# A change to a kernel

A Trainium2 kernel in raw Bass. Each change is traced through the code before it is run; then its result is given, and at the end why.

## The inputs

The reference program's inputs, by name, type and shape:

~~~text
L0_attn_x: float32 [8, 256, 128]
L0_attn_w_qkv: float32 [128, 384]
L0_attn_w_out: float32 [128, 128]
L0_attn_b_out: float32 [128]
L0_attn_void_q: float32 [1, 16, 1, 8]
L0_attn_void_k: float32 [1, 16, 1, 8]
L0_attn_void_v: float32 [1, 16, 1, 8]
L0_attn_attention_trace: float32 [16, 1, 1]
L0_attn_temperature_factor: float32 [16, 1, 1]
L0_ffn_Wqkv: float32 [6, 128, 3072]
L0_ffn_q_scale: float32 [6, 64]
L0_ffn_k_scale: float32 [6, 64]
L0_ffn_Wo: float32 [6, 1024, 128]
L0_ffn_ln_g: float32 [6, 128]
L0_ffn_ln_b: float32 [6, 128]
L0_ffn_W1: float32 [6, 128, 682]
L0_ffn_b1: float32 [6, 682]
L0_ffn_W2: float32 [6, 341, 128]
L0_ffn_b2: float32 [6, 128]
~~~

## The kernel

This version passes the check below. Parts that the changes do not touch are left out, as marked.

~~~python
from contextlib import ExitStack
import numpy as np
import concourse.bass as bass
from concourse import mybir
F32 = mybir.dt.float32
F32R = mybir.dt.float32r
BF16 = mybir.dt.bfloat16
ALU = mybir.AluOpType
ACT = mybir.ActivationFunctionType
AX_X = mybir.AxisListType.X
P = 128
B, N, D = 8, 256, 128
TT = N // P
# ... lines 14 to 17 left out
DEPTH, H, DH, WIN = 6, 16, 64, 32
INNER = H * DH
NG = 4
HG = H // NG
# ... lines 22 to 24 left out
ITERS = DEPTH * B
FI = int(D * 4 * 2 / 3)
FCH = [(0, 128), (128, 128), (256, FI - 256)]
QKV = 3 * INNER
PIECE = QKV // B
LN_EXP = "natural_log_exp_and_others"
NORM_G = 2.0 ** 10
NVEC = 9
def shape_constants():
# ... lines 34 to 40 left out
    scale = base[None, :] ** power[:, None]
    scale = np.concatenate([scale, scale], -1)
# ... lines 43 to 66 left out
def bass_dual_attention(nc: bass.Bass, A: dict, out: bass.AP):
    with ExitStack() as ctx:
        def sb(name, shape, dt=F32):
            return ctx.enter_context(nc.sbuf_tensor(name, shape, dt))
        PS = ctx.enter_context(nc.psum_tensor("PS", [P, 8, 512], F32))
# ... lines 72 to 76 left out
        mean_mat = sb("mean_mat", [P, P])
        rot = sb("rot", [P, DEPTH * 2 * TT * 2 * DH])
        vec_all = sb("vec_all", [P, DEPTH * NVEC])
        vec = sb("vec", [P, NVEC])
        x_tok = sb("x_tok", [P, TILES * D])
        xT = sb("xT", [P, B * (N + 1)])
        stat = sb("stat", [P, 4, TILES])
        wg = sb("wg", [P, 3 * D])
        wgo = sb("wgo", [P, D])
        bo = sb("bo", [P, D])
        temp = sb("temp", [GH, 6])
# ... lines 88 to 102 stand in the diff
        xh = sb("xh", [P, N], F32R)
        xl = sb("xl", [P, N], F32R)
        rmx = sb("rmx", [P, 2, TT * HG])
        rsum = sb("rsum", [P, 2, TT * HG])
        rinv = sb("rinv", [P, 2, TT * HG])
        ss = sb("ss", [P, 16])
        ssm = sb("ssm", [P, 2, 16])
        ssl = sb("ssl", [P, 2, 16])
        guess = sb("guess", [P, 2, 16])
        one_half = sb("one_half", [P, 16])
        newton = sb("newton", [P, 3, 16])
        rn = sb("rn", [P, 2, 16])
# ... lines 115 to 124 stand in the diff
        hT = sb("hT", [P, 3, N])
        arena = sb("arena", [P, 17280])
        taken = [0]
# ... lines 128 to 143 left out
        sq = part(1024)
# ... lines 145 to 150 left out
        pr = part(1024).rearrange("p (u h t k) -> p u h t k", u=2, t=TT, h=HG)
        pT0 = part(HG * (P + WIN)).rearrange("p (h n) -> p h n", h=HG)
        pT1 = part(HG * P).rearrange("p (h n) -> p h n", h=HG)
        oT = part(2048).rearrange("p (c n) -> p c n", c=2 * NG)
        hg = part(3 * 512).rearrange("p (c n) -> p c n", c=3)
# ... lines 156 to 165 left out
        S = {n: ctx.enter_context(nc.semaphore(n)) for n in names}
        block = ctx.enter_context(nc.Block())
        def unit(i, g, back=0):
            return i + (g - back) // NG, (g - back) % NG
        def done(i, g, back=0):
            return i * NG + (g - back + 1)
        def live(i):
            return not isinstance(i, int) or 0 <= i < ITERS
        def layer_of(i):
            if isinstance(i, int):
                return i // B
            return nc.s_assert_within(i >> 3, 0, DEPTH - 1, skip_runtime_bounds_check_because="iterations end before ITERS")
        def wait(eng, name, value):
# ... lines 179 to 191 stand in the diff
            return b * GU + (c - back + 1)
        def glive(b):
            return not isinstance(b, int) or 0 <= b < B
        def gsweep(eng, body):
            body(0)
            body(1)
            with eng.Fori(2, B) as b:
                body(b)
            body(B)
        def state(rows, b, shift):
            return xT[rows, bass.ds(b * (N + 1) + 1 - shift, N)]
        lower, upper = slice(0, D // 2), slice(D // 2, D)
        @block.sync
        def _(sp):
# ... lines 206 to 219 left out
            sp.dma_start(voidv[:, :, 0:GD], vv_src.to_broadcast([P, GH, GD])).then_inc(S["ld_gw"], 16)
            sp.dma_start(bo[:, :], A["L0_attn_b_out"].rearrange("(a d) -> a d", a=1).to_broadcast([P, D])).then_inc(S["ld_gw"], 16)
# ... lines 222 to 252 left out
            for l in range(1, DEPTH):
                c = (l + 1) % 2 * QKV
                sp.wait_ge(S["ld_raw"], 16 * (l + 1))
                sp.wait_ge(S["split_lo"], 1 + B * (l - 1))
                sp.dma_start(w_raw[:, c:c + QKV], A["L0_ffn_Wqkv"][(l + 1) % DEPTH]).then_inc(S["ld_raw"], 16)
                sp.wait_ge(S["f_y"], B * l)
                load_wo(l)
                sp.wait_ge(S["f_hg"], 3 * B * l)
                load_w1(l)
                sp.wait_ge(S["f_y2"], B * l)
# ... lines 263 to 269 left out
        def _(pool):
            pool.memset(vec_all[:, :], 0.0).then_inc(S["vec_clear"], 1)
# ... lines 272 to 282 left out
            for u in range(2):
                last = pool.tensor_tensor(gkz3[:, u * GH:(u + 1) * GH, N], head_col[:, :],
                                          voidk[:, 0:1].to_broadcast([P, GH]), ALU.mult)
            last.then_inc(S["voidk_set"], 1)
            def spread_keys(b):
                pool.wait_ge(S["g_k"], b + 1)
                wait(pool, "g_s", (b - 1) * GU)
                u = b & 1
# ... lines 291 to 297 stand in the diff
            def g_body(b):
                for c in range(GU):
                    j, cj = gunit(b, c, 1)
                    if glive(j):
# ... lines 302 to 304 left out
                        pool.tensor_copy(gpv[:, bass.ds((j & 1) * (TT * GH) + t * GH + h0, 2)], gp[:, cj % 4, :, N]).then_inc(S["g_void"], 1)
# ... lines 306 to 320 left out
            pool.wait_ge(S["g_res"], B)
            pool.wait_ge(S["g_void"], GU * B)
# ... lines 323 to 325 left out
            def body(i):
                for g in range(NG):
                    j, gj = unit(i, g, 2)
                    if live(j):
                        k = gj % 2
                        p2 = pr[:, k].rearrange("p h t k -> p (h t) k")
                        pool.wait_ge(S["inv_set"], done(i, g, 2))
                        pool.tensor_tensor(p2, p2, rinv[:, k, :].unsqueeze(2).to_broadcast([P, TT * HG, 2 * WIN]),
                                           ALU.mult).then_inc(S["pn_set"], 1)
                    if live(i):
                        k = g % 2
                        pool.wait_ge(S["t2_set"], done(i, g))
                        pool.tensor_tensor(t1[:, k, :], t1[:, k, :], t2, ALU.add).then_inc(S["add_set"], 1)
                        pool.wait_ge(S["ssm_set"], done(i, g))
                        pool.wait_ge(S["guess_set"], done(i, g))
                        pool.tensor_tensor(newton[:, 0, :], guess[:, k, :], guess[:, k, :], ALU.mult).then_inc(S["nw1_set"], 1)
                        pool.wait_ge(S["nw1_set"], done(i, g))
                        pool.tensor_tensor(newton[:, 1, :], newton[:, 0, :], ssm[:, k, :], ALU.mult).then_inc(S["nw2_set"], 1)
                        pool.wait_ge(S["nw2_set"], done(i, g))
                        pool.tensor_tensor(newton[:, 2, :], newton[:, 1, :], one_half[:, :], ALU.add).then_inc(S["nw3_set"], 1)
                        pool.wait_ge(S["nw3_set"], done(i, g))
                        pool.tensor_tensor(rn[:, k, :], newton[:, 2, :], guess[:, k, :], ALU.mult).then_inc(S["rn_set"], 1)
                        pool.wait_ge(S["add_set"], done(i, g))
                        pool.wait_ge(S["rn_set"], done(i, g))
                        wait(pool, "tk_mm", done(i, g, 2))
                        pool.tensor_tensor(
                            qn[:, k, :].rearrange("p (u d) -> p u d", d=DH), t1[:, k, :].rearrange("p (u d) -> p u d", d=DH),
                            rn[:, k, :].unsqueeze(2).to_broadcast([P, 16, DH]), ALU.mult).then_inc(S["qn_set"], 1)
                    if g == 2 and live(i):
                        c0 = (((i >> 3) + 1) & 1) * QKV + (i & 7) * PIECE
                        pool.wait_ge(S["split_hi"], i + 2)
                        pool.tensor_tensor(wl_flat[:, bass.ds(c0, PIECE)], w_raw[:, bass.ds(c0, PIECE)],
                                           wh_flat[:, bass.ds(c0, PIECE)].bitcast(F32), ALU.subtract).then_inc(S["split_lo"], 1)
            sweep(pool, body)
        @block.scalar
        def _(act):
            act.preload_act_table_set(LN_EXP)
            act.wait_ge(S["ln_step"], 3)
            act.activation(sq_tok, xc_tok, ACT.Square).then_inc(S["ln_sq"], 1)
            act.wait_ge(S["ln_step"], 6)
            act.activation(stat[:, 1, :], stat[:, 3, :], ACT.Ln).then_inc(S["ln_guess"], 1)
            act.wait_ge(S["ln_guess"], 1)
            act.activation(stat[:, 0, :], stat[:, 1, :], ACT.Exp, scale=-0.5).then_inc(S["ln_guess"], 1)
            act.wait_ge(S["ld_raw"], 16)
            act.activation(wh_flat[:, 0:QKV], w_raw[:, 0:QKV], ACT.Copy).then_inc(S["split_hi"], 1)
            act.wait_ge(S["zeroed"], 1)
            xT3 = xT[:, :].rearrange("p (b n) -> p b n", b=B)
            for b in range(B):
                act.wait_ge(S["xn_t"], b // 2 + 1)
                act.activation(xT3[:, b, 1:], PS[:, b // 2, (b % 2) * N:(b % 2 + 1) * N], ACT.Copy).then_inc(S["state_set"], 1)
# ... lines 376 to 391 stand in the diff
                        if isinstance(b, int) and b == 0:
                            act.wait_ge(S["ones_set"], 1)
                        act.activation(gv[:, :, :, 0:GD], PS[:, 7, 0:N].rearrange("p (t h d) -> p t h d", t=TT, h=GH), ACT.Copy).then_inc(S["g_v"], 1)
                    j, cj = gunit(b, c, 1)
                    if glive(j):
                        act.wait_ge(S["g_sub"], gdone(b, c, 1))
                        act.activation(gp[:, cj % 4], gp[:, cj % 4], ACT.Exp).then_inc(S["g_exp"], 1)
                    j, cj = gunit(b, c, 2)
                    if glive(j):
                        act.wait_ge(S["g_pt"], gdone(b, c, 2))
                        wait(act, "g_o", gdone(b, c, 4))
                        act.activation(gpT[:, cj % 2], PS[:, 4, :], ACT.Copy).then_inc(S["g_pT"], 1)
                    j, cj = gunit(b, c, 3)
                    if glive(j) and cj % 4 == 3:
                        n = cj // 4
                        act.wait_ge(S["g_o"], gdone(b, c, 3))
                        wait(act, "g_tok", 4 * j + n - 1)
# ... lines 409 to 415 stand in the diff
            g_body(1)
            with act.Fori(2, B - 1) as b:
                g_body(b)
            g_body(B - 1, more=False)
            g_body(B)
            def lead_state(i):
                b = i & (B - 1)
                act.activation(xh[lower, :], state(lower, b, 0), ACT.Copy)
                act.activation(xh[upper, :], state(upper, b, 1), ACT.Copy).then_inc(S["xh_set"], 1)
            lead_state(0)
# ... lines 426 to 437 stand in the diff
                        act.wait_ge(S["f_ln"], i - 1)
                        act.activation(rs[:, :], rs[:, :], ACT.Exp, scale=-0.5).then_inc(S["f_guess"], 1)
# ... lines 440 to 451 stand in the diff
                        act.activation(v[:, g].rearrange("p t n -> p (t n)"), PS[:, 2, :], ACT.Copy).then_inc(S["v_set"], 1)
                    j, gj = unit(i, g, 1)
                    if live(j):
                        k = gj % 2
                        act.wait_ge(S["tq_mm"], done(i, g, 1))
                        wait(act, "s_mm", done(i, g, 3))
                        act.activation(qT[:, k].rearrange("p a n -> p (a n)"), PS[:, 3, :], ACT.Copy).then_inc(S["qT_set"], 1)
                        act.wait_ge(S["tk_mm"], done(i, g, 1))
# ... lines 460 to 474 stand in the diff
                        lead_state(i + 1)
                    j, gj = unit(i, g, 2)
                    if live(j):
                        act.wait_ge(S["pt_mm"], done(i, g, 2))
                        wait(act, "o_mm", done(i, g, 3))
                        src = PS[:, 6, :].rearrange("p (h n) -> p h n", h=HG)
                        for t in range(TT):
                            dst = (pT0, pT1)[t]
                            for w in range(NW):
                                k0, s0, q0 = (w - 1) * WIN, t * 2 * WIN, w * WIN
                                if w == 0:
                                    moves = [(s0 + WIN, WIN, dst, 0, 0)] + [(s0, WIN, pT0, P - WIN, P)] * t
                                elif k0 % (2 * WIN) == 0:
                                    moves = [(s0, 2 * WIN, dst, k0, q0)]
                                else:
                                    moves = [(s0, WIN, dst, k0, q0), (s0 + WIN, WIN, dst, k0 + WIN, q0)]
# ... lines 491 to 501 stand in the diff
                        if gj == 0:
                            wait(act, "f_y", j)
                        act.activation(oT[:, 2 * gj:2 * gj + 2, :].rearrange("p c n -> p (c n)"), PS[:, 2, :], ACT.Copy).then_inc(S["o_set"], 1)
                    if g == 1 and live(i):
# ... lines 506 to 511 stand in the diff
            dve.wait_ge(S["ld_gw"], 16 * 7)
            dve.tensor_scalar(temp[:, 3:4], temp[:, 0:1], -1.0, None, ALU.mult).then_inc(S["temp_set"], 1)
            dve.wait_ge(S["temp_set"], 1)
            dve.tensor_tensor(temp[:, 2:3], temp[:, 0:1], temp[:, 3:4], ALU.max).then_inc(S["temp_set"], 1)
            dve.wait_ge(S["temp_set"], 2)
            dve.tensor_tensor(temp[:, 3:4], temp[:, 2:3], temp[:, 1:2], ALU.mult).then_inc(S["temp_set"], 1)
            dve.wait_ge(S["temp_set"], 3)
            dve.tensor_scalar(temp[:, 4:5], temp[:, 3:4], 1.0, 1.0, ALU.add, ALU.max).then_inc(S["temp_set"], 1)
            dve.wait_ge(S["temp_set"], 4)
            dve.reciprocal(temp[:, 5:6], temp[:, 4:5]).then_inc(S["temp_set"], 1)
# ... lines 522 to 524 left out
            dve.tensor_reduce(stat[:, 0, :], x3, AX_X, ALU.add).then_inc(S["ln_step"], 1)
            dve.wait_ge(S["ln_step"], 1)
            dve.tensor_scalar(stat[:, 1, :], stat[:, 0, :], 1.0 / D, None, ALU.mult).then_inc(S["ln_step"], 1)
            dve.wait_ge(S["ln_step"], 2)
            dve.tensor_tensor(xc3, x3, stat[:, 1, :].unsqueeze(2).to_broadcast([P, TILES, D]), ALU.subtract).then_inc(S["ln_step"], 1)
            dve.tensor_tensor(x3, x3, bo[:, :].unsqueeze(1).to_broadcast([P, TILES, D]), ALU.add).then_inc(S["ln_step"], 1)
            dve.wait_ge(S["ln_sq"], 1)
            dve.tensor_reduce(stat[:, 2, :], sq_tok.rearrange("p (a d) -> p a d", d=D), AX_X, ALU.add).then_inc(S["ln_step"], 1)
            dve.wait_ge(S["ln_step"], 5)
            dve.tensor_scalar(stat[:, 3, :], stat[:, 2, :], 1.0 / D, 1e-5, ALU.mult, ALU.add).then_inc(S["ln_step"], 1)
            dve.wait_ge(S["ln_guess"], 2)
            dve.scalar_tensor_tensor(out=stat[:, 1, :], in0=stat[:, 0, :], scalar=-0.5, in1=stat[:, 0, :], op0=ALU.mult, op1=ALU.mult).then_inc(S["ln_step"], 1)
            dve.wait_ge(S["ln_step"], 7)
            dve.tensor_tensor(stat[:, 2, :], stat[:, 1, :], stat[:, 3, :], ALU.mult).then_inc(S["ln_step"], 1)
            dve.wait_ge(S["ln_step"], 8)
            dve.scalar_tensor_tensor(out=stat[:, 1, :], in0=stat[:, 2, :], scalar=1.5, in1=stat[:, 0, :], op0=ALU.add, op1=ALU.mult).then_inc(S["ln_step"], 1)
            dve.wait_ge(S["ln_step"], 9)
            dve.tensor_tensor(xc3, xc3, stat[:, 1, :].unsqueeze(2).to_broadcast([P, TILES, D]), ALU.mult).then_inc(S["ln_step"], 1)
            dve.wait_ge(S["spread_mm"], 1)
            dve.tensor_scalar(qscale[:, :], PS[:, 7, 0:1], float(D) ** -0.5, None, ALU.mult).then_inc(S["qscale_set"], 1)
# ... lines 545 to 549 left out
            def g_body(b):
                for c in range(GU):
# ... lines 552 to 569 left out
                    if c == 5 and glive(b - 1):
# ... lines 571 to 573 left out
                        dve.tensor_tensor(
                            gacc.rearrange("p (t h) d -> p t h d", t=TT),
                            void.rearrange("p (t h) -> p t h", t=TT).unsqueeze(3).to_broadcast([P, TT, GH, GD + 1]),
                            voidv[:, :, :].unsqueeze(1).to_broadcast([P, TT, GH, GD + 1]), ALU.mult).then_inc(S["g_num"], 1)
                        dve.wait_ge(S["g_num"], b)
                        dve.wait_ge(S["g_tokev"], 4 * b)
                        dve.tensor_tensor(gacc[:, :, :], gacc[:, :, :], gtok[:, :, :], ALU.add).then_inc(S["g_acc"], 1)
                        dve.wait_ge(S["g_acc"], b)
                        dve.reciprocal(gden[:, :], gacc[:, :, GD]).then_inc(S["g_den"], 1)
                        dve.wait_ge(S["g_den"], b)
                        wait(dve, "g_attT_mm", b - 1)
                        dve.tensor_tensor(gatt[:, :, :].rearrange("p t (h d) -> p (t h) d", h=GH), gacc[:, :, 0:GD],
                                          gden[:, :].unsqueeze(2).to_broadcast([P, TT * GH, GD]), ALU.mult).then_inc(S["g_att"], 1)
                    if c == 8 and glive(b - 1):
                        rows = x_tok[:, bass.ds((b - 1) * (TT * D), TT * D)]
                        dve.wait_ge(S["g_y"], b)
                        dve.tensor_tensor(rows, rows, PS[:, 7, 0:N], ALU.add).then_inc(S["g_res"], 1)
            gsweep(dve, g_body)
            def trail_state(i):
                b = i & (B - 1)
                dve.wait_ge(S["xh_set"], i + 1)
                dve.tensor_tensor(xl[lower, :], state(lower, b, 0), xh[lower, :].bitcast(F32), ALU.subtract)
                dve.tensor_tensor(xl[upper, :], state(upper, b, 1), xh[upper, :].bitcast(F32), ALU.subtract).then_inc(S["xl_set"], 1)
# ... lines 597 to 656 stand in the diff
                        cos = rot[:, bass.ds(layer * (2 * ROT), ROT)].rearrange("p (u d) -> p u d", d=DH)
                        sin = rot[:, bass.ds(layer * (2 * ROT) + ROT, ROT)].rearrange("p (u d) -> p u d", d=DH)
                        t4 = t1[:, k].rearrange("p (u h d) -> p u h d", u=4, h=HG)
                        for t in range(TT):
                            dve.wait_ge(S["sq_set"], TT * (done(i, g) - 1) + t + 1)
# ... lines 662 to 683 stand in the diff
                        for lo, hi in ((0, hd), (hd, 0)):
# ... lines 685 to 708 stand in the diff
                rows = x_tok[:, 4 * q * D:4 * (q + 1) * D]
                dve.tensor_tensor(rows, rows, PS[:, q, :], ALU.add).then_inc(S["o_add"], 1)
        @block.tensor
        def _(pe):
# ... lines 713 to 722 left out
            def g_keys(b):
                pe.matmul(misc, wg[:, D:2 * D], state(slice(0, P), b, 0), start=True, stop=True).then_inc(S["g_k_mm"], 1)
            pe.wait_ge(S["state_set"], B)
# ... lines 726 to 728 left out
            def g_body(b, more=True):
                for c in range(GU):
                    if glive(b) and c == 0:
                        wait(pe, "g_k", b + 1)
                        pe.matmul(misc, wg[:, 0:D], state(slice(0, P), b, 0), start=True, stop=True).then_inc(S["g_q_mm"], 1)
                        pe.wait_ge(S["g_q"], b + 1)
# ... lines 735 to 789 left out
                    if c == 7 and glive(b - 1):
                        pe.wait_ge(S["g_attT"], b)
# ... lines 792 to 805 left out
            def body(i):
                for g in range(NG):
                    if live(i):
                        if g == 0:
                            pe.wait_ge(S["xl_set"], i + 1)
                            pe.wait_ge(S["split_lo"], 1 + (i >> 3) * B)
                        if isinstance(i, int) and i == 0 and g == 0:
                            pe.wait_ge(S["g_res"], B)
                            pe.wait_ge(S["g_void"], GU * B)
                        u = (i >> 3) & 1
                        parts = ((xh, wh), (xh, wl), (xl, wh))
                        wait(pe, "t2_set", done(i, g, 1))
                        for t in range(TT):
# ... lines 819 to 825 stand in the diff
                            for n, (x, w) in enumerate(parts):
                                last = pe.matmul(PS[:, 2, t * GC:(t + 1) * GC], x[:, t * P:(t + 1) * P], w[:, bass.ds(u, 1), 2, g * GC:(g + 1) * GC].squeeze(1),
                                                 start=(n == 0), stop=(n == 2))
                        last.then_inc(S["s_v"], 1)
                    j, gj = unit(i, g, 1)
                    if live(j):
                        k = gj % 2
                        pe.wait_ge(S["qn_set"], done(i, g, 1))
                        for q, (free, mm) in enumerate((("qT_set", "tq_mm"), ("kz_set", "tk_mm"))):
                            wait(pe, free, done(i, g, 2))
                            for a in range(PR):
                                for t in range(TT):
# ... lines 838 to 852 stand in the diff
                        pe.wait_ge(S["pn_set"], done(i, g, 2))
                        wait(pe, "pT_set", done(i, g, 3))
# ... lines 855 to 860 stand in the diff
                        pe.wait_ge(S["qT_set"], done(i, g, 1))
                        pe.wait_ge(S["kz_set"], done(i, g, 1))
                        wait(pe, "sub_set", done(i, g, 2))
                        scores = PS[:, 5, :].rearrange("p (h t k) -> p h t k", h=HG, t=TT)
# ... lines 865 to 871 left out
                        last.then_inc(S["s_mm"], 1)
                    j, gj = unit(i, g, 2)
                    if live(j):
# ... lines 875 to 877 left out
                        wait(pe, "o_set", done(i, g, 3))
                        for a in range(PR):
                            for t, q0, probs in ((0, 0, pT0), (1, P, pT1)):
                                for e in range(2):
                                    h = 2 * a + e
                                    n = probs.shape[2]
                                    last = pe.matmul(PS[e * DH:(e + 1) * DH, 2, a * N + q0:a * N + q0 + n],
                                                     v[:, gj, t, h * DH:(h + 1) * DH], probs[:, h, :],
# ... lines 886 to 911 stand in the diff
                pe.wait_ge(S["ld_w1"], 16 * ((f >> 3) + 1))
                wait(pe, "f_hgc", 3 * f + c)
                for half in range(2):
                    w0 = half * FI + c0
                    last = pe.matmul(PS[0:n, 7, half * N:(half + 1) * N], w1[:, w0:w0 + n], xn[:, :], start=True, stop=True)
                last.then_inc(S["f_hg"], 1)
            sweep(pe, body)
            pe.wait_ge(S["state_set"], B + ITERS)
# ... lines 920 to 942 left out
~~~

## The check

Each version is built for the chip and then run in the instruction-level simulator with its race detector on. The run must end, and the outputs must be finite and agree with the reference within bounds. A version can fail by a data race, a semaphore race, a deadlock, NaN or inf, wrong values, a read of memory that it has not written, or a refusal by the build. The simulator fills memory that was never written with NaN and refuses most reads of bytes that still belong to an earlier tile.

## Change 1, to the kernel above

~~~diff
--- before.py
+++ after.py
@@ -88,15 +88,13 @@
         qscale = sb("qscale", [P, 1])
         voidk = sb("voidk", [P, 1])
         voidv = sb("voidv", [P, GH, GD + 1])
-        gq = sb("gq", [P, N])
-        gk = sb("gk", [P, N])
-        xg = sb("xg", [P, N])
+        shared = sb("shared", [P, 4, N])
+        gq, gk, xg, gattT = (shared[:, k, :] for k in range(4))
         gv = sb("gv", [P, TT, GH, 32])
         gmx = sb("gmx", [P, 2, 2])
         gpv = sb("gpv", [P, 2 * TT * GH])
         gden = sb("gden", [P, TT * GH])
         gatt = sb("gatt", [P, TT, D])
-        gattT = sb("gattT", [P, N])
         w_raw = sb("w_raw", [P, 2 * QKV])
         wh = sb("wh", [P, 2, 3, INNER], F32R)
         wl = sb("wl", [P, 2, 3, INNER], F32R)
@@ -115,10 +113,9 @@
         wo = sb("wo", [P, INNER // P, D])
         w1 = sb("w1", [P, 2 * FI])
         w2 = sb("w2", [P, 3, D])
-        x1 = sb("x1", [P, N])
+        x1 = shared[:, 0:2, :]
+        xc, xc2 = shared[:, 2, :], shared[:, 3, :]
         xs2 = sb("xs2", [P, N])
-        xc = sb("xc", [P, N])
-        xc2 = sb("xc2", [P, N])
         var = sb("var", [P, N])
         rs = sb("rs", [P, N])
         xn = sb("xn", [P, N])
@@ -179,13 +176,12 @@
             if not isinstance(value, int) or value > 0:
                 eng.wait_ge(S[name], value)
         def sweep(eng, body):
-            body(0)
-            body(1)
-            body(2)
-            with eng.Fori(3, ITERS) as i:
+            for i in range(4):
                 body(i)
-            body(ITERS)
-            body(ITERS + 1)
+            with eng.Fori(4, ITERS) as i:
+                body(i)
+            for i in range(ITERS, ITERS + 3):
+                body(i)
         def gunit(b, c, back=0):
             return b + (c - back) // GU, (c - back) % GU
         def gdone(b, c, back=0):
@@ -291,7 +287,7 @@
                 for h0 in range(0, GH, 4):
                     dst = gkz[:, bass.ds(u * (GH * NK) + h0 * NK, 4 * NK)].rearrange("p (h k) -> p h k", h=4)
                     last = pool.tensor_tensor(
-                        dst[:, :, 0:N], gk[:, :].unsqueeze(1).to_broadcast([P, 4, N]),
+                        dst[:, :, 0:N], gk.unsqueeze(1).to_broadcast([P, 4, N]),
                         head_col[:, h0:h0 + 4].unsqueeze(2).to_broadcast([P, 4, N]), ALU.mult)
                 last.then_inc(S["g_kz"], 1)
             spread_keys(0)
@@ -376,16 +372,16 @@
             def take_keys(b):
                 act.wait_ge(S["g_k_mm"], b + 1)
                 wait(act, "g_kz", b)
-                act.activation(gk[:, :], PS[:, 7, 0:N], ACT.Copy).then_inc(S["g_k"], 1)
+                act.activation(gk, PS[:, 7, 0:N], ACT.Copy).then_inc(S["g_k"], 1)
             take_keys(0)
             def g_body(b, more=True):
                 for c in range(GU):
                     if glive(b) and c == 0:
                         act.wait_ge(S["g_q_mm"], b + 1)
                         act.wait_ge(S["qscale_set"], 1)
-                        act.activation(gq[:, :], PS[:, 7, 0:N], ACT.Copy, scale=qscale[:, 0:1]).then_inc(S["g_q"], 1)
+                        act.activation(gq, PS[:, 7, 0:N], ACT.Copy, scale=qscale[:, 0:1]).then_inc(S["g_q"], 1)
                         wait(act, "g_v_mm", b)
-                        act.activation(xg[:, :], state(slice(0, P), b, 0), ACT.Copy).then_inc(S["g_x"], 1)
+                        act.activation(xg, state(slice(0, P), b, 0), ACT.Copy).then_inc(S["g_x"], 1)
                     if glive(b) and c == 3:
                         act.wait_ge(S["g_v_mm"], b + 1)
                         wait(act, "g_o", b * GU)
@@ -409,7 +405,7 @@
                         act.activation(goT[:, n % 2, :], PS[:, 5, 0:N], ACT.Copy).then_inc(S["g_oT"], 1)
                     if c == 6 and glive(b - 1):
                         act.wait_ge(S["g_attT_mm"], b)
-                        act.activation(gattT[:, :], PS[:, 7, 0:N], ACT.Copy).then_inc(S["g_attT"], 1)
+                        act.activation(gattT, PS[:, 7, 0:N], ACT.Copy).then_inc(S["g_attT"], 1)
                     if c == 9 and glive(b) and more:
                         take_keys(b + 1)
             g_body(0)
@@ -426,12 +422,6 @@
             act.wait_ge(S["cleared"], 1)
             def body(i):
                 for g in range(NG):
-                    j, gj = unit(i, g, 2)
-                    if live(j):
-                        k = gj % 2
-                        act.wait_ge(S["sub_set"], done(i, g, 2))
-                        act.activation(pr[:, k].rearrange("p h t k -> p (h t k)"), pr[:, k].rearrange("p h t k -> p (h t k)"),
-                                       ACT.Exp).then_inc(S["exp_set"], 1)
                     if g == 0 and live(i - 2):
                         act.wait_ge(S["f_ve"], i - 1)
                         act.activation(rs[:, :], var[:, :], ACT.Ln).then_inc(S["f_ln"], 1)
@@ -440,12 +430,13 @@
                     if g == 3 and live(i - 1):
                         act.wait_ge(S["f_x1"], i)
                         wait(act, "f_xc", i - 1)
-                        act.activation(xs2[lower, :], x1[lower, :], ACT.Copy)
-                        act.activation(xs2[upper, 1:], x1[upper, 0:N - 1], ACT.Copy).then_inc(S["f_xs2"], 1)
+                        own = bass.ds((i - 1) & 1, 1)
+                        act.activation(xs2[lower, :], x1[lower, own].squeeze(1), ACT.Copy)
+                        act.activation(xs2[upper, 1:], x1[upper, own, 0:N - 1].squeeze(1), ACT.Copy).then_inc(S["f_xs2"], 1)
                     if live(i):
-                        act.wait_ge(S["s_qk"], done(i, g))
                         wait(act, "ss_set", done(i, g, 1))
                         for t in range(TT):
+                            act.wait_ge(S["s_qk"], TT * (done(i, g) - 1) + t + 1)
                             act.activation(sq[:, t * 512:(t + 1) * 512], PS[:, t, :], ACT.Square).then_inc(S["sq_set"], 1)
                         act.wait_ge(S["s_v"], done(i, g))
                         wait(act, "o_mm", done(i, g, 4))
@@ -460,15 +451,6 @@
                         kt = PS[:, 4, :].rearrange("p (a n) -> p a n", a=PR)
                         act.activation(kz[0:DH, k, :, 0, WIN:], kt[0:DH], ACT.Copy)
                         act.activation(kz[DH:P, k, :, 1, WIN:], kt[DH:P], ACT.Copy).then_inc(S["kz_set"], 1)
-                    if live(i):
-                        act.wait_ge(S["ssm_set"], done(i, g))
-                        act.activation(ssl[:, g % 2, :], ssm[:, g % 2, :], ACT.Ln, scale=-2.0).then_inc(S["ssl_set"], 1)
-                        act.wait_ge(S["ssl_set"], done(i, g))
-                        wait(act, "rn_set", done(i, g, 2))
-                        act.activation(guess[:, g % 2, :], ssl[:, g % 2, :], ACT.Exp, scale=-0.5).then_inc(S["guess_set"], 1)
-                    if g == 3 and live(i - 1):
-                        act.wait_ge(S["f_xc"], i)
-                        act.activation(xc2[:, :], xc[:, :], ACT.Square).then_inc(S["f_sq"], 1)
                     if g == 3 and (not isinstance(i, int) or i + 1 < ITERS) and live(i):
                         act.wait_ge(S["s_v"], done(i, 3))
                         act.wait_ge(S["state_set"], i + 2)
@@ -491,11 +473,21 @@
                                 for r, n, to, d0, c0 in moves:
                                     last = act.activation(to[d0:d0 + n, :, c0:c0 + WIN], src[r:r + n, :, q0:q0 + WIN], ACT.Copy)
                         last.then_inc(S["pT_set"], 1)
-                    if g == 1 and live(i - 2):
-                        for c, (_, n) in enumerate(FCH):
-                            act.wait_ge(S["f_hgc"], 3 * (i - 2) + c + 1)
-                            act.activation(hg[0:n, c, N:], hg[0:n, c, N:], ACT.Gelu, bias=vec[0:n, 5 + c:6 + c]).then_inc(S["f_gate"], 1)
-                        act.preload_act_table_set(LN_EXP)
+                    if live(i):
+                        act.wait_ge(S["ssm_set"], done(i, g))
+                        act.activation(ssl[:, g % 2, :], ssm[:, g % 2, :], ACT.Ln, scale=-2.0).then_inc(S["ssl_set"], 1)
+                        act.wait_ge(S["ssl_set"], done(i, g))
+                        wait(act, "rn_set", done(i, g, 2))
+                        act.activation(guess[:, g % 2, :], ssl[:, g % 2, :], ACT.Exp, scale=-0.5).then_inc(S["guess_set"], 1)
+                    if g == 3 and live(i - 1):
+                        act.wait_ge(S["f_xc"], i)
+                        act.activation(xc2, xc, ACT.Square).then_inc(S["f_sq"], 1)
+                    j, gj = unit(i, g, 1)
+                    if live(j):
+                        k = gj % 2
+                        act.wait_ge(S["sub_set"], done(i, g, 1))
+                        act.activation(pr[:, k].rearrange("p h t k -> p (h t k)"), pr[:, k].rearrange("p h t k -> p (h t k)"),
+                                       ACT.Exp).then_inc(S["exp_set"], 1)
                     j, gj = unit(i, g, 2)
                     if live(j):
                         act.wait_ge(S["o_mm"], done(i, g, 2))
@@ -506,6 +498,11 @@
                         c0 = (((i >> 3) + 1) & 1) * QKV + (i & 7) * PIECE
                         act.wait_ge(S["ld_raw"], 16 * ((i >> 3) + 2))
                         act.activation(wh_flat[:, bass.ds(c0, PIECE)], w_raw[:, bass.ds(c0, PIECE)], ACT.Copy).then_inc(S["split_hi"], 1)
+                    if g == 2 and live(i - 2):
+                        for c, (_, n) in enumerate(FCH):
+                            act.wait_ge(S["f_hgc"], 3 * (i - 2) + c + 1)
+                            act.activation(hg[0:n, c, N:], hg[0:n, c, N:], ACT.Gelu, bias=vec[0:n, 5 + c:6 + c]).then_inc(S["f_gate"], 1)
+                        act.preload_act_table_set(LN_EXP)
             sweep(act, body)
         @block.vector
         def _(dve):
@@ -597,60 +594,48 @@
             trail_state(0)
             dve.wait_ge(S["rot_set"], 1)
             ROT = TT * 2 * DH
+            def normalise(f):
+                dve.wait_ge(S["f_guess"], f + 1)
+                wait(dve, "f_hg", 3 * f)
+                dve.scalar_tensor_tensor(out=xn[:, :], in0=rs[:, :], scalar=-0.5, in1=rs[:, :], op0=ALU.mult, op1=ALU.mult).then_inc(S["f_n1"], 1)
+                dve.wait_ge(S["f_n1"], f + 1)
+                dve.tensor_tensor(var[:, :], xn[:, :], var[:, :], ALU.mult).then_inc(S["f_n2"], 1)
+                dve.wait_ge(S["f_n2"], f + 1)
+                dve.scalar_tensor_tensor(out=rs[:, :], in0=var[:, :], scalar=1.5, in1=rs[:, :], op0=ALU.add, op1=ALU.mult).then_inc(S["f_rs"], 1)
+                dve.wait_ge(S["f_rs"], f + 1)
+                dve.tensor_tensor(var[:, :], xc, rs[:, :], ALU.mult).then_inc(S["f_xr"], 1)
+                dve.wait_ge(S["f_xr"], f + 1)
+                dve.wait_ge(S["f_vec"], f + 1)
+                dve.tensor_scalar(xn[:, :], var[:, :], vec[:, 0:1], vec[:, 1:2], ALU.mult, ALU.add).then_inc(S["f_xn"], 1)
+            def take_hidden(f, c):
+                n = FCH[c][1]
+                dve.wait_ge(S["f_hg"], 3 * f + c + 1)
+                wait(dve, "f_h", 3 * f)
+                dve.tensor_copy(hg[0:n, c, :], PS[0:n, 7, :]).then_inc(S["f_hgc"], 1)
             def body(i):
                 for g in range(NG):
                     j, gj = unit(i, g, 2)
                     if live(j):
                         k = gj % 2
-                        s3 = PS[:, 5, :].rearrange("p (u k) -> p u k", k=2 * WIN)
-                        dve.wait_ge(S["s_mm"], done(i, g, 2))
-                        dve.tensor_reduce(rmx[:, k, :], s3, AX_X, ALU.max).then_inc(S["mx_set"], 1)
-                        dve.wait_ge(S["mx_set"], done(i, g, 2))
-                        wait(dve, "pt_mm", done(i, g, 4))
-                        dve.tensor_tensor(pr[:, k].rearrange("p h t k -> p (h t) k"), s3,
-                                          rmx[:, k, :].unsqueeze(2).to_broadcast([P, TT * HG, 2 * WIN]), ALU.subtract).then_inc(S["sub_set"], 1)
-                    if g == 3 and live(i - 2):
-                        f = i - 2
-                        dve.wait_ge(S["f_y2"], f + 1)
-                        if live(i - 1):
-                            dve.wait_ge(S["f_y"], f + 2)
-                        new = xT[:, bass.ds((f & 7) * (N + 1) + 1, N)]
-                        dve.scalar_tensor_tensor(out=new, in0=PS[:, 7, 0:N], scalar=vec[:, 8:9], in1=x1[:, :],
-                                                 op0=ALU.add, op1=ALU.add).then_inc(S["state_set"], 1)
+                        dve.wait_ge(S["exp_set"], done(i, g, 2))
+                        dve.tensor_reduce(rsum[:, k, :], pr[:, k].rearrange("p h t k -> p (h t) k"), AX_X, ALU.add).then_inc(S["sum_set"], 1)
+                        dve.wait_ge(S["sum_set"], done(i, g, 2))
+                        dve.reciprocal(rinv[:, k, :], rsum[:, k, :]).then_inc(S["inv_set"], 1)
+                    if g == 0 and live(i - 2):
+                        dve.wait_ge(S["f_var"], i - 1)
+                        dve.tensor_scalar(var[:, :], PS[:, 7, N:2 * N], 1e-5, None, ALU.add).then_inc(S["f_ve"], 1)
+                    if g == 1 and live(i - 2):
+                        take_hidden(i - 2, 0)
+                    if g == 2 and live(i - 2):
+                        take_hidden(i - 2, 2)
                     if g == 3 and live(i - 1):
                         f = i - 1
                         dve.wait_ge(S["f_y"], f + 1)
-                        dve.wait_ge(S["state_set"], B + f)
-                        dve.tensor_tensor(x1[:, :], PS[:, 7, N:2 * N], xT[:, bass.ds((f & 7) * (N + 1) + 1, N)], ALU.add).then_inc(S["f_x1"], 1)
-                    if g == 0 and live(i - 2):
-                        f = i - 2
-                        dve.tensor_copy(vec[:, :], vec_all[:, bass.ds(layer_of(f) * NVEC, NVEC)]).then_inc(S["f_vec"], 1)
-                        dve.wait_ge(S["f_var"], f + 1)
-                        wait(dve, "f_hg", 3 * f)
-                        dve.tensor_scalar(var[:, :], PS[:, 7, N:2 * N], 1e-5, None, ALU.add).then_inc(S["f_ve"], 1)
-                    def normalise():
-                        f = i - 2
-                        dve.wait_ge(S["f_guess"], f + 1)
-                        dve.scalar_tensor_tensor(out=xn[:, :], in0=rs[:, :], scalar=-0.5, in1=rs[:, :], op0=ALU.mult, op1=ALU.mult).then_inc(S["f_n1"], 1)
-                        dve.wait_ge(S["f_n1"], f + 1)
-                        dve.tensor_tensor(var[:, :], xn[:, :], var[:, :], ALU.mult).then_inc(S["f_n2"], 1)
-                        dve.wait_ge(S["f_n2"], f + 1)
-                        dve.scalar_tensor_tensor(out=rs[:, :], in0=var[:, :], scalar=1.5, in1=rs[:, :], op0=ALU.add, op1=ALU.mult).then_inc(S["f_rs"], 1)
-                        dve.wait_ge(S["f_rs"], f + 1)
-                        dve.tensor_tensor(var[:, :], xc[:, :], rs[:, :], ALU.mult).then_inc(S["f_xr"], 1)
-                        dve.wait_ge(S["f_xr"], f + 1)
-                        dve.wait_ge(S["f_vec"], f + 1)
-                        dve.tensor_scalar(xn[:, :], var[:, :], vec[:, 0:1], vec[:, 1:2], ALU.mult, ALU.add).then_inc(S["f_xn"], 1)
-                    def take_hidden(c):
-                        n = FCH[c][1]
-                        dve.wait_ge(S["f_hg"], 3 * (i - 2) + c + 1)
-                        wait(dve, "f_h", 3 * (i - 2))
-                        dve.tensor_copy(hg[0:n, c, :], PS[0:n, 7, :]).then_inc(S["f_hgc"], 1)
-                    if g == 1 and live(i - 2):
-                        take_hidden(1)
+                        dve.wait_ge(S["state_set"], B - 1 + f)
+                        dve.tensor_tensor(x1[:, bass.ds(f & 1, 1)].squeeze(1), PS[:, 7, N:2 * N],
+                                          xT[:, bass.ds((f & 7) * (N + 1) + 1, N)], ALU.add).then_inc(S["f_x1"], 1)
                     k = g % 2
                     if live(i):
-                        dve.wait_ge(S["s_qk"], done(i, g))
                         wait(dve, "qn_set", done(i, g, 2))
                         qk4 = PS[:, 0:2, :].rearrange("p t (q h d) -> p (t q) h d", q=2, h=HG)
                         layer = layer_of(i)
@@ -662,22 +647,6 @@
                             u2 = slice(2 * t, 2 * t + 2)
                             last = dve.tensor_tensor(t4[:, u2], qk4[:, u2], cos[:, u2].unsqueeze(2).to_broadcast([P, 2, HG, DH]), ALU.mult)
                         last.then_inc(S["t1_set"], 1)
-                    j, gj = unit(i, g, 2)
-                    if live(j):
-                        kj = gj % 2
-                        dve.wait_ge(S["exp_set"], done(i, g, 2))
-                        dve.tensor_reduce(rsum[:, kj, :], pr[:, kj].rearrange("p h t k -> p (h t) k"), AX_X, ALU.add).then_inc(S["sum_set"], 1)
-                        dve.wait_ge(S["sum_set"], done(i, g, 2))
-                        dve.reciprocal(rinv[:, kj, :], rsum[:, kj, :]).then_inc(S["inv_set"], 1)
-                    if live(i):
-                        dve.wait_ge(S["sq_set"], TT * done(i, g))
-                        dve.tensor_reduce(ss[:, :], sq.rearrange("p (u d) -> p u d", d=DH), AX_X, ALU.add).then_inc(S["ss_set"], 1)
-                        dve.wait_ge(S["ss_set"], done(i, g))
-                        wait(dve, "nw2_set", done(i, g, 2))
-                        dve.tensor_scalar(ssm[:, k, :], ss[:, :], 1e-24, -0.5 * NORM_G ** 2, ALU.max, ALU.mult).then_inc(S["ssm_set"], 1)
-                    if g == 0 and live(i - 2):
-                        normalise()
-                    if live(i):
                         hd = DH // 2
                         wait(dve, "add_set", done(i, g, 1))
                         o4 = t2.rearrange("p (u h d) -> p u h d", u=4, h=HG)
@@ -685,24 +654,46 @@
                             last = dve.tensor_tensor(o4[:, :, :, lo:lo + hd], qk4[:, :, :, hi:hi + hd],
                                                      sin[:, :, lo:lo + hd].unsqueeze(2).to_broadcast([P, 4, HG, hd]), ALU.mult)
                         last.then_inc(S["t2_set"], 1)
+                        dve.tensor_reduce(ss[:, :], sq.rearrange("p (u d) -> p u d", d=DH), AX_X, ALU.add).then_inc(S["ss_set"], 1)
+                        dve.wait_ge(S["ss_set"], done(i, g))
+                        wait(dve, "nw2_set", done(i, g, 2))
+                        dve.tensor_scalar(ssm[:, k, :], ss[:, :], 1e-24, -0.5 * NORM_G ** 2, ALU.max, ALU.mult).then_inc(S["ssm_set"], 1)
+                    if g == 0 and live(i - 3):
+                        f = i - 3
+                        dve.wait_ge(S["f_y2"], f + 1)
+                        new = xT[:, bass.ds((f & 7) * (N + 1) + 1, N)]
+                        dve.scalar_tensor_tensor(out=new, in0=PS[:, 7, 0:N], scalar=vec[:, 8:9], in1=x1[:, bass.ds(f & 1, 1)].squeeze(1),
+                                                 op0=ALU.add, op1=ALU.add).then_inc(S["state_set"], 1)
                     if g == 0 and live(i - 2):
-                        take_hidden(0)
+                        if live(i - 3):
+                            dve.wait_ge(S["state_set"], B + i - 2)
+                        dve.tensor_copy(vec[:, :], vec_all[:, bass.ds(layer_of(i - 2) * NVEC, NVEC)]).then_inc(S["f_vec"], 1)
+                        normalise(i - 2)
                     if g == 1 and live(i - 2):
-                        take_hidden(2)
-                    if g == 2 and live(i - 2):
+                        take_hidden(i - 2, 1)
+                    if g == 3 and live(i - 1):
+                        dve.wait_ge(S["f_mean"], i)
+                        dve.wait_ge(S["f_xs2"], i)
+                        dve.tensor_tensor(xc, xs2[:, :], PS[:, 7, 0:N], ALU.subtract).then_inc(S["f_xc"], 1)
+                    if g == 3 and live(i) and (not isinstance(i, int) or i + 1 < ITERS):
+                        trail_state(i + 1)
+                    if g == 3 and live(i - 2):
                         f = i - 2
                         for c, (_, n) in enumerate(FCH):
                             dve.wait_ge(S["f_gate"], 3 * f + c + 1)
                             wait(dve, "f_y2", f)
                             dve.scalar_tensor_tensor(out=hT[0:n, c, :], in0=hg[0:n, c, 0:N], scalar=vec[0:n, 2 + c:3 + c], in1=hg[0:n, c, N:],
                                                      op0=ALU.add, op1=ALU.mult).then_inc(S["f_h"], 1)
-                    if g == 3 and live(i - 1):
-                        f = i - 1
-                        dve.wait_ge(S["f_mean"], f + 1)
-                        dve.wait_ge(S["f_xs2"], f + 1)
-                        dve.tensor_tensor(xc[:, :], xs2[:, :], PS[:, 7, 0:N], ALU.subtract).then_inc(S["f_xc"], 1)
-                    if g == 3 and live(i) and (not isinstance(i, int) or i + 1 < ITERS):
-                        trail_state(i + 1)
+                    j, gj = unit(i, g, 1)
+                    if live(j):
+                        k = gj % 2
+                        s3 = PS[:, 5, :].rearrange("p (u k) -> p u k", k=2 * WIN)
+                        dve.wait_ge(S["s_mm"], done(i, g, 1))
+                        dve.tensor_reduce(rmx[:, k, :], s3, AX_X, ALU.max).then_inc(S["mx_set"], 1)
+                        dve.wait_ge(S["mx_set"], done(i, g, 1))
+                        wait(dve, "pt_mm", done(i, g, 3))
+                        dve.tensor_tensor(pr[:, k].rearrange("p h t k -> p (h t) k"), s3,
+                                          rmx[:, k, :].unsqueeze(2).to_broadcast([P, TT * HG, 2 * WIN]), ALU.subtract).then_inc(S["sub_set"], 1)
             sweep(dve, body)
             for q in range(4):
                 dve.wait_ge(S["o_t"], q + 1)
@@ -819,7 +810,7 @@
                             for n, (x, w) in enumerate(parts):
                                 last = pe.matmul(PS[:, t, :], x[:, t * P:(t + 1) * P], w[:, bass.ds(u, 1), 0:2, g * GC:(g + 1) * GC].squeeze(1),
                                                  start=(n == 0), stop=(n == 2))
-                        last.then_inc(S["s_qk"], 1)
+                            last.then_inc(S["s_qk"], 1)
                         wait(pe, "v_set", done(i, g, 1))
                         wait(pe, "o_set", done(i, g, 3))
                         for t in range(TT):
@@ -838,15 +829,6 @@
                                     c = (t * 2 + q) * GC + a * P
                                     last = pe.transpose(PS[:, 3 + q, a * N + t * P:a * N + (t + 1) * P], qn[:, k, c:c + P], ident[:, :])
                             last.then_inc(S[mm], 1)
-                    if g == 0 and live(i - 2):
-                        hidden(i - 2, 0)
-                    if g == 1 and live(i - 2):
-                        hidden(i - 2, 2)
-                    if g == 3 and live(i - 1):
-                        f = i - 1
-                        pe.wait_ge(S["f_xs2"], f + 1)
-                        pe.wait_ge(S["state_set"], B + f)
-                        pe.matmul(PS[:, 7, 0:N], mean_mat[:, :], xs2[:, :], start=True, stop=True).then_inc(S["f_mean"], 1)
                     j, gj = unit(i, g, 2)
                     if live(j):
                         k = gj % 2
@@ -855,6 +837,25 @@
                         for h in range(HG):
                             last = pe.transpose(PS[:, 6, h * P:(h + 1) * P], pr[:, k, h].rearrange("p t k -> p (t k)"), ident[:, :])
                         last.then_inc(S["pt_mm"], 1)
+                    if g == 0 and live(i - 3):
+                        f = i - 3
+                        pe.wait_ge(S["f_h"], 3 * (f + 1))
+                        pe.wait_ge(S["ld_w2"], 32 * ((f >> 3) + 1))
+                        if live(i - 2):
+                            pe.wait_ge(S["f_ve"], f + 2)
+                        for c, (_, n) in enumerate(FCH):
+                            last = pe.matmul(PS[:, 7, 0:N], w2[0:n, c, :], hT[0:n, c, :], start=(c == 0), stop=(c == 2))
+                        last.then_inc(S["f_y2"], 1)
+                    if g == 1 and live(i - 2):
+                        hidden(i - 2, 1)
+                    if g == 2 and live(i - 1):
+                        pe.wait_ge(S["o_set"], 4 * i)
+                        pe.wait_ge(S["ld_wo"], 16 * (((i - 1) >> 3) + 1))
+                        wait(pe, "f_hgc", 3 * (i - 1))
+                        attention_out(0, NG)
+                    if g == 3 and live(i - 1):
+                        pe.wait_ge(S["f_xs2"], i)
+                        pe.matmul(PS[:, 7, 0:N], mean_mat[:, :], xs2[:, :], start=True, stop=True).then_inc(S["f_mean"], 1)
                     j, gj = unit(i, g, 1)
                     if live(j):
                         k = gj % 2
@@ -886,26 +887,20 @@
                                                      start=(t == 0), stop=(t == 1), skip_group_check=True)
                         last.then_inc(S["o_mm"], 1)
                     if g == 0 and live(i - 2):
-                        hidden(i - 2, 1)
-                    if g == 2 and live(i - 2):
-                        f = i - 2
-                        pe.wait_ge(S["f_h"], 3 * (f + 1))
-                        pe.wait_ge(S["ld_w2"], 32 * ((f >> 3) + 1))
-                        for c, (_, n) in enumerate(FCH):
-                            last = pe.matmul(PS[:, 7, 0:N], w2[0:n, c, :], hT[0:n, c, :], start=(c == 0), stop=(c == 2))
-                        last.then_inc(S["f_y2"], 1)
+                        if live(i - 3):
+                            pe.wait_ge(S["state_set"], B + i - 2)
+                        hidden(i - 2, 0)
+                    if g == 1 and live(i - 2):
+                        hidden(i - 2, 2)
                     if g == 2 and live(i - 1):
-                        f = i - 1
-                        pe.wait_ge(S["o_set"], 4 * (f + 1))
-                        pe.wait_ge(S["ld_wo"], 16 * ((f >> 3) + 1))
-                        wait(pe, "f_hgc", 3 * f)
-                        for c in range(INNER // P):
-                            last = pe.matmul(PS[:, 7, N:2 * N], wo[:, c, :], oT[:, c, :], start=(c == 0), stop=(c == INNER // P - 1))
-                        last.then_inc(S["f_y"], 1)
+                        attention_out(NG, 2 * NG).then_inc(S["f_y"], 1)
                     if g == 3 and live(i - 1):
-                        f = i - 1
-                        pe.wait_ge(S["f_sq"], f + 1)
-                        pe.matmul(PS[:, 7, N:2 * N], mean_mat[:, :], xc2[:, :], start=True, stop=True).then_inc(S["f_var"], 1)
+                        pe.wait_ge(S["f_sq"], i)
+                        pe.matmul(PS[:, 7, N:2 * N], mean_mat[:, :], xc2, start=True, stop=True).then_inc(S["f_var"], 1)
+            def attention_out(c0, c1):
+                for c in range(c0, c1):
+                    last = pe.matmul(PS[:, 7, N:2 * N], wo[:, c, :], oT[:, c, :], start=(c == 0), stop=(c == 2 * NG - 1))
+                return last
             def hidden(f, c):
                 c0, n = FCH[c]
                 pe.wait_ge(S["f_xn"], f + 1)
~~~

### Trace

1. The hunks, in order.
 - `shared` [P, 4, N] replaces gq, gk, xg and gattT. x1 becomes slots 0:2 of it, xc slot 2 and xc2 slot 3.
 - `sweep` runs heads 0..3, the loop 4..191 and tails 192..194.
 - ACT: exp moves from lag 2 to lag 1 late in a step. Guess, xc square and gelu move later. `s_qk` is waited on per half.
 - DVE: max/subtract moves to lag 1 at the step's end. The state update moves to lag 3 at g == 0. The hidden copies, hT and the vec copy move.
 - PE: `s_qk` counts 2 per unit. y2 moves to body f+3, g == 0. The attention projection is split in two, and bank 7 work is reordered.

2. Do the aliases clobber the global phase? The first x1 write (body 1, g 3) waits for `f_y` >= 1. PE posts that only after `pe.wait_ge(S["g_res"], B)` and `g_void` GU*B. The last gattT read feeds `g_y`, and DVE waits for it before `g_res`. gq, gk and xg feed the same results. xc follows `f_mean` and xc2 follows `f_xc`, both later still. Closed by the `g_res` wait.

3. x1 slots. Body i, g 3 writes slot (i-1)&1, last used by f = i-3. That value is read by the state update in body i, g 0, earlier on DVE. Its wait `B - 1 + f` = B+i-2 is exactly the count after that update: body 4 gives 10, and states 0 and 1 make 10. ACT's read of the old slot ended before `f_xs2`, which DVE awaited. The later DVE read of x1 follows `f_y2`, reached through f_x1, f_xs2, f_mean and f_var, so the same-engine read after write is covered. The Trainium skill asks for such a wait, since DRAIN gives none.

4. Per-half `s_qk`. Unit number n = done(i, g). PE posts 2n-1 after bank 0 and 2n after bank 1. ACT waits for `TT * (n - 1) + t + 1`, which is 1, 2 for unit 1 and 767, 768 for unit 384 if it existed in that count; this range needs correcting.

5. Correction: ITERS is 48, so the loop is 4..47, the tails are 48..50, the last unit is 192 and its waits are 383 and 384. DVE dropped its own `s_qk` wait but waits for `sq_set` 2n-1 and 2n before each bank, and ACT posts those after `s_qk`. DVE on bank 0 beside ACT on bank 1 is two banks. PE refills only after `t2_set` n-1. The `ss` reduction sits after both sq waits. Closed.

6. Bank 7, body i, where any two engines must be kept apart:
 - g0: DVE reads var from N:2N and posts f_ve i-1. PE y2 (f = i-3) waits for `f_ve` f+2 = i-1. DVE reads y2 and posts state B+i-2. hidden 0 waits for that and for `f_xn`.
 - g1: DVE copy 0, PE hidden 1 after f_hgc 3f+1, DVE copy 1, PE hidden 2.
 - g2: DVE copy 2 makes f_hgc 3(i-1). PE attention_out waits for exactly that.
 - g3: f_y, x1 read, xs2, mean, xc read, square, var.
 Each write waits for the previous reader. In body 2, y2 is absent and hidden 0 follows f_xn, behind f_ve. In body 50, y2 lacks the f_ve wait, but f_h 144 follows the gelus and the copies.

7. Does the split projection lose its accumulation? The group opens mid g2 and ends at the end of g2. In between PE writes bank 5 (scores) and bank 2 (outputs). The Trainium skill's PSUM page says `first_mm` clears the bits of its own bank only, and no other bank 7 matmul falls between. c == 0 starts and c == 7 stops. Closed.

8. oT. The first half waits for `o_set` 4i. ACT has posted unit 4i by the end of step g1 (n = 4i+2, lag 2). ACT overwrites oT for body i at g2 after `wait(act, "f_y", j)` = i, posted at PE's end of g2. Before that post PE needs only qT, kz and pT, all earlier on ACT. No cycle.

9. Softmax order at step n.
 - DVE end: s_mm(n-1), max, pt_mm(n-3), subtract into pr[n%2]. The previous tenant of that slot is n-3, so the pt_mm wait frees it.
 - ACT exp(n-1) follows. At step n+1 DVE starts with the sum and Pool multiplies.
 - rinv(n-2) overwrites rinv(n-4), whose Pool read ended before pt_mm(n-4), waited on before subtract(n-2).
 - Scores(n-1) overwrite bank 5 after sub_set(n-2), posted in step n-1.

10. Is there a cycle among the engines in step n? PE qkv(n) needs t2(n-1). ACT squares follow, then v(n). PE transposes(n-1) need qn(n-1), hence guess(n-1), which is in ACT's previous step. pt(n-2) needs pn(n-2), hence the sum at DVE's start, hence exp(n-2) in ACT's previous step. ACT pT(n-2) then passes, and guess(n) needs ssm(n), after squares(n). exp(n-1) needs the subtract, after scores(n-1), which need qT and kz(n-1), earlier on ACT. o(n-2) comes last. Every edge points forward.

11. The feed-forward additions to that order.
 - g0: DVE awaits f_y2 after posting the sum, f_ve and ssm, and PE's y2 needs only f_ve and the previous body's f_h. f_guess is at ACT's start. hidden 0 follows.
 - g1: copy 0 needs hidden 0 from PE's end of g0. Copy 1 needs hidden 1, whose waits are f_hgc 3f+1 and pn.
 - g2: the gelu is last on ACT, and copy 2 is early on DVE.
 - g3: x1 needs f_y from g2. ACT's xs2 comes first in its step, PE mean is before the scores, DVE xc is after ssm, and the ACT square is after the guess. Trail needs xh_set, which ACT posts before pT and without needing xc. hT needs the g2 gelus.
 Closed.

12. vec and state. The old vec[8] is read by state(i-3), then `state_set` B+i-2 is awaited, then the vec copy for i-2. ACT's gelus of i-3 ended before hT in the previous body. lead_state(i+1) needs i+2, while B+i-2 = i+6 is already there. xT slot f&7 is overwritten in body f+3, after the x1 read in body f+1.

13. rs, var, xn, hg and hT. xn waits for f_hg 3f. ACT's Ln into rs waits for f_ve, after the older f_xr. hg copies wait for f_h 3f, posted in the last body. hT waits for f_y2 = f, posted in g0.

14. Weights and tails. load_wo waits for f_y 8l (body 8l) and is needed in body 8l+1. load_w1 waits for f_hg 24l (body 8l+1) and is needed in body 8l+2. load_w2 waits for f_y2 8l (body 8l+2, g0) and is needed in body 8l+3. The last state update runs in body 50 and reaches B+48, the value PE's tail awaits. `own` with squeeze follows the form `w[:, bass.ds(u, 1), ...].squeeze(1)`. SBUF use shrinks. Lines 875 to 877 (waits before the o matmuls) are left out, and their surrounding order is unchanged.

15. Weighing: no fault was found. The riskiest access is y2 writing bank 7 in body f+3 between the var read and hidden 0. The `f_ve` f+2 wait and hidden 0's `state_set` B+i-2 wait close it. The forecast is that the version passes.

Verdict before the run: it passes the check (chance of passing: 87 in 100).

### Result

The version passed the check.

## Why change 1 passed

A near version failed with a data race:

~~~text
RaceCondition: Single-core race (core 0)
WRITE(vec) without proper synchronization with prior op READ(vec) which is DVE instruction #496, but this WRITE is only synchronized with DVE instructions through #494.
Prior Instruction I-3190 : DVE TensorScalarPtr wait:S[f_y2]>=1 out=[dt.float32@xT_set+1:[[2056, 128], [1, 256]]] in=[dt.float32@PS_set+3584:[[4096, 128], [1, 256]], dt.float32@vec_set+8:[[9, 128], [1, 1]], dt.float32@shared_set:[[1024, 128], [1, 256]]] op0=AluOpType.add reverse0=False op1=AluOpType.add reverse1=False apply_transpose=False is_tensor_scalar_addr=False is_scalar_tensor_tensor=True is_tensor_tensor_scan=False negate_second_output=False  update:S[state_set]++1
[cut]
~~~

From that version to this one:

~~~diff
--- before.py
+++ after.py
@@ -666,4 +666,6 @@
                                                  op0=ALU.add, op1=ALU.add).then_inc(S["state_set"], 1)
                     if g == 0 and live(i - 2):
+                        if live(i - 3):
+                            dve.wait_ge(S["state_set"], B + i - 2)
                         dve.tensor_copy(vec[:, :], vec_all[:, bass.ds(layer_of(i - 2) * NVEC, NVEC)]).then_inc(S["f_vec"], 1)
                         normalise(i - 2)
~~~

The easiest place to break is `vec`. At g == 0 of body i, DVE's state update for f = i-3 reads `vec[:, 8:9]`. The next write on the same engine is `dve.tensor_copy(vec[:, :], ...)` for i-2. Between them stands `dve.wait_ge(S["state_set"], B + i - 2)`. The update raises `state_set` to B + (i-3) + 1 = B+i-2, so the wait is met only when that read has completed.

The near version lacks exactly this wait and its `live(i - 3)` guard. Its message names READ(vec) as DVE instruction #496, input `vec_set+8`, with `wait:S[f_y2]>=1`. That is f = 0 in body 3, where the wait asks for 9. The WRITE(vec) was synchronized only through #494.

The rule comes from the message: the race detector wants this later DVE write of `vec` ordered after the earlier DVE read, by a wait or an explicit drain. The Trainium skill measures a stale same-engine read-after-write on DVE.

The kernel before the change copied `vec` at g == 0 after an update at g == 3 of the previous body. There `dve.wait_ge(S["state_set"], B + f)` before x1, with f = i-1, awaited that update. The new x1 wait comes at g == 3, after the copy, so it could not protect `vec`.

The trace in hindsight. The forecast was right. Step 12 decided it: update, `state_set` B+i-2, then copy.

False: step 1, "the loop 4..191 and tails 192..194": ITERS is 48, so 4..47 and 48..50, as step 5 corrects. Step 8, "needs only qT, kz and pT": PE also waits for `qn_set`, `pn_set`, `sub_set` and, at g2, `f_hgc` 3(i-1). Step 11, "needs only f_ve and the previous body's f_h": `ld_w2` too; and "whose waits are f_hgc 3f+1 and pn": `hidden` itself waits for `f_xn`, `ld_w1` and `f_hgc`.

Step 2 on `g_y`, step 14 on the o-matmul waits and the weight loads rest partly on left-out lines. The pass settles these and the bank 7 order for the simulator only.

To carry over. When an update that reads a shared buffer is moved next to the copy that refills it on the same VectorE queue, check that a wait that covers the reader (here one on its own increment, with the exact count) or an explicit drain still stands between them.
